# A change to a kernel

A Trainium2 kernel in raw Bass. Each change is traced through the code before it is run; then its result is given, and at the end why.

## The inputs

From the reference program:

~~~python
kernel_name = 'mk_perceiver_d2_seqx_r2_b8dc39'
~~~

The reference program's inputs, by name, type and shape:

~~~text
x: float32 [4, 128, 512]
ctx_1024: float32 [4, 2048, 512]
mask_1_bf0: bool [1]
L0_xattn_W1: float32 [512, 512]
L0_xattn_b1: float32 [512]
L0_xattn_W2: float32 [512, 512]
L0_xattn_b2: float32 [512]
L0_xattn_W3: float32 [512, 512]
L0_attn_beta: float32 [16]
L0_attn_Wq: float32 [512, 512]
L0_attn_bq: float32 [512]
L0_attn_Wk: float32 [512, 512]
L0_attn_bk: float32 [512]
L0_attn_Wv: float32 [512, 512]
L0_attn_bv: float32 [512]
L0_attn_Wo: float32 [512, 512]
L0_attn_bo: float32 [512]
L0_ffn_Wg: float32 [8, 512]
L0_ffn_W1: float32 [8, 1024, 512]
L0_ffn_W2: float32 [8, 1024, 512]
L0_ffn_W3: float32 [8, 512, 1024]
L1_xattn_Wq: float32 [512, 512]
L1_xattn_Wk: float32 [512, 512]
L1_xattn_Wv: float32 [512, 512]
L1_xattn_Wo: float32 [512, 512]
L1_attn_W_qkv: float32 [3072, 512]
L1_attn_b_qkv: float32 [3072]
L1_attn_W_o: float32 [512, 1024]
L1_attn_b_o: float32 [512]
L1_ffn_w1: float32 [2048, 512]
L1_ffn_b1: float32 [2048]
L1_ffn_w2: float32 [512, 2048]
L1_ffn_b2: float32 [512]
~~~

## The kernel

This version passes the check below. Parts that the changes do not touch are left out, as marked.

~~~python
from contextlib import ExitStack
import concourse.bass as bass
from concourse import mybir
from concourse.alu_op_type import AluOpType as ALU
ACT = mybir.ActivationFunctionType
AX = mybir.AxisListType.X
F32 = mybir.dt.float32
F32R = mybir.dt.float32r
BF16 = mybir.dt.bfloat16
P = 128
D = 512
KC = D // P
NB = 4
T = NB * P
SK = 2048
CH = 512
NCH = SK // CH
NE = 8
HE = 1024
UE = HE // P
H0, DH0 = 16, 32
H1, DH1 = 16, 64
DQ = H1 * DH1
FF = 2048
FC = FF // P
KB = 256
MAGIC = 1.5 * 2.0 ** 23
NEG = -3.0e38
AHEAD = 1
LAST = 6
def build(nc, a, out, stages=LAST):
    ctx = ExitStack()
    with ctx:
        def sb(name, shape, dt=F32):
            return ctx.enter_context(nc.sbuf_tensor(name, shape, dt))
        def sem(name):
            return ctx.enter_context(nc.semaphore(name))
        X = sb("X", [P, NB, D])
        Y = sb("Y", [P, NB, D])
        XT = sb("XT", [P, KC, T])
        BI = sb("BI", [P, 8 * KB])
        FA = sb("FA", [P, 104 * KB])
        RA = sb("RA", [P, 64 * KB], F32R)
# ... lines 44 to 46 left out
        ones = sb("ones", [P, P])
# ... lines 48 to 50 left out
        rstd = sb("rstd", [P, NB])
        root = sb("root", [P, NB])
        rtmp = sb("rtmp", [P, NB])
        sm = sb("sm", [P, 256])
        bcol = sb("bcol", [P, 32])
        PS = ctx.enter_context(nc.psum_tensor("PS", [P, 8 * 512], F32))
        TB = (4, 5, 7, 4)
        def bank(i, n=1):
            return PS[:, 512 * i:512 * (i + n)]
        def fa(kb, n):
            return FA[:, kb * KB:(kb + n) * KB]
        def ra(kb, n):
            return RA[:, kb * KB:(kb + n) * KB]
        def v3(ap, n):
            return ap.rearrange("p (a n) -> p a n", a=n)
# ... lines 66 to 81 left out
        NST = 4
# ... lines 83 to 94 left out
        d_wq = v3(fa(80, 8), KC)
        d_ws = [v3(fa(48 + 8 * i, 8), KC) for i in range(2)]
# ... lines 97 to 103 left out
        d_rx = sb("d_rx", [P, D])
# ... lines 105 to 111 left out
        def e_head(g, j):
            return 8 * (g // 2) + 2 * j + g % 2
        def e_place(h):
            return 8 * (h // 8) + 4 * (h % 2) + h % 8 // 2
        e_nm, e_rs, e_ri = g_[:, 0:64], g_[:, 64:128], g_[:, 128:192]
        f_w1 = v3(fa(0, 32), KC)
        f_w2 = v3(fa(32, 32), FC)
        f_w1b = v3(fa(64, 16).bitcast(BF16), KC)
        f_w2b = v3(fa(80, 16).bitcast(BF16), FC)
        f_h = [fa(8 * i, 8) for i in range(2)]
        f_sq = fa(16, 8)
        f_hb = [fa(24 + 4 * i, 4).bitcast(BF16) for i in range(2)]
        f_ht = [v3(fa(32 + 4 * i, 4).bitcast(BF16), FC) for i in range(2)]
        f_yb = v3(fa(40, 4).bitcast(BF16), NB)
        f_yt = v3(fa(44, 4).bitcast(BF16), KC)
        const_ready = sem("const_ready")
        const_step = sem("const_step")
        x_landed = sem("x_landed")
        out_stored = sem("out_stored")
# ... lines 131 to 158 left out
        proj_done = sem("proj_done")
        x_added = sem("x_added")
# ... lines 161 to 188 left out
        c_acc = sem("c_acc")
        dw_landed = [sem(f"d_w{i}_landed") for i in range(4)]
# ... lines 191 to 199 left out
        d_pj = sem("d_pj")
# ... lines 201 to 226 left out
        e_zevd = sem("e_zevd")
        fw_landed = [sem(f"f_w{i}_landed") for i in range(2)]
        fb_landed = sem("f_b_landed")
        f_abs = sem("f_abs")
        f_tot = sem("f_tot")
        f_wq = sem("f_wq")
        f_ybd = sem("f_ybd")
        f_yt_t = sem("f_yt_t")
        f_ytd = sem("f_ytd")
        f_m1 = sem("f_m1")
        f_hd = sem("f_hd")
        f_gel = sem("f_gel")
        f_hsq = sem("f_hsq")
        f_hbd = sem("f_hbd")
        f_t = sem("f_t")
        f_htd = sem("f_htd")
        f_m2 = sem("f_m2")
        block = ctx.enter_context(nc.Block())
        @block.sync
        def _(sp):
# ... lines 247 to 250 left out
            for b in range(NB):
                for c in range(NCH):
                    if b:
                        sp.wait_ge(a_s, 4 * (b - 1) + c + 1)
                    sp.dma_start(a_ct[c], a["ctx_t"][NCH * b + c]).then_inc(act_landed[c], 16)
                if b == 0:
                    sp.wait_ge(a_q, 4)
# ... lines 258 to 262 left out
            if stages >= 2:
# ... lines 264 to 267 left out
                for i, name in enumerate(("l0a_bq", "l0a_bk", "l0a_bv", "l0a_bo")):
                    sp.dma_start(BI[:, D * i:D * (i + 1)], a[name].partition_broadcast(P)).then_inc(bb_landed, 16)
                sp.dma_start(sm[:, 64:80], a["beta"].partition_broadcast(P)).then_inc(bb_landed, 16)
            if stages >= 3:
                sp.wait_ge(b_p, 12)
                for u in range(NST):
                    sp.dma_start(c_st[u], a["moe_w"][u]).then_inc(c_landed[u], 16)
                sp.wait_ge(proj_done, 8)
                sp.dma_start(c_wg, a["wgt"]).then_inc(cg_landed, 16)
                with sp.Fori(1, NE * UE // NST) as q:
# ... lines 278 to 280 left out
                            "u p a n -> p u a n")).then_inc(c_landed[j], 16)
            if stages >= 4:
                sp.wait_ge(c_lo3, NE * UE)
                sp.wait_ge(c_acc, NE + AHEAD)
                for i in range(2):
                    sp.dma_start(d_ws[i], a["l1x_w"][1 + i]).then_inc(dw_landed[1 + i], 16)
                sp.dma_start(d_wq, a["l1x_w"][0]).then_inc(dw_landed[0], 16)
                for j in range(2):
                    sp.dma_start(d_st[j], a["ctx_t"][j]).then_inc(d_landed[j], 16)
                with sp.Fori(1, NB * NCH // 2) as q:
                    for j in range(2):
                        sp.wait_ge(d_lo, q * 2 + (j - 1))
                        sp.dma_start(d_st[j].unsqueeze(1), a["ctx_t"][bass.ds(q * 2 + j, 1)].rearrange(
                            "u p a n -> p u a n")).then_inc(d_landed[j], 16)
                sp.wait_ge(d_s, 4 * H0 * NB + AHEAD)
                sp.dma_start(d_wo, a["l1x_w"][3]).then_inc(dw_landed[3], 16)
            if stages >= 5:
                sp.wait_ge(d_lo, NB * NCH)
                sp.dma_start(e_w[0], a["l1a_w"][0]).then_inc(ew_landed[0], 16)
                sp.wait_ge(proj_done, 12)
                for i in range(1, 3):
                    sp.dma_start(e_w[i], a["l1a_w"][i]).then_inc(ew_landed[i], 16)
                sp.dma_start(BI[:, 0:DQ], a["l1a_bv"].partition_broadcast(P)).then_inc(eb_landed, 16)
                sp.dma_start(BI[:, DQ:DQ + D], a["l1a_bo"].partition_broadcast(P)).then_inc(eb_landed, 16)
                sp.wait_ge(e_pj, 8)
                sp.dma_start(e_wo, a["l1a_wo"]).then_inc(ew_landed[3], 16)
            if stages >= 6:
                sp.wait_ge(proj_done, 16)
                sp.dma_start(f_w1, a["w1t_f"]).then_inc(fw_landed[0], 16)
                sp.dma_start(f_w2, a["w2t_f"]).then_inc(fw_landed[1], 16)
                sp.wait_ge(x_added, 16)
                sp.dma_start(BI[:, :], a["l1f_b1"].partition_broadcast(P)).then_inc(fb_landed, 16)
                sp.dma_start(d_rx[:, :], a["l1f_b2"].partition_broadcast(P)).then_inc(fb_landed, 16)
            sp.wait_ge(x_added, 4 * stages if stages < 3 else 4 * (stages - 1))
            if stages == 3:
                sp.wait_ge(c_acc, NE + AHEAD)
            sp.dma_start(out.rearrange("b p d -> p b d"), X[:, :, :]).then_inc(out_stored, 16)
            sp.wait_ge(out_stored, 16)
        @block.gpsimd
        def _(pool):
            pool.memset(ident[:, :], 0.0).then_inc(const_step, 1)
            pool.memset(caus[:, :], 0.0).then_inc(const_step, 1)
            pool.memset(ones[:, :], 1.0).then_inc(const_ready, 1)
            for e in range(NE):
                pool.memset(rev8[:, e:e + 1], float(NE - e)).then_inc(const_ready, 1)
            pool.wait_ge(const_step, 2)
            pool.affine_select(out=ident[:, :], in_=ident[:, :], compare_op=ALU.not_equal, fill=1.0, base=0,
                               pattern=[[-1, P]], channel_multiplier=1).then_inc(const_step, 1)
            pool.affine_select(out=caus[:, :], in_=caus[:, :], compare_op=ALU.is_ge, fill=NEG, base=0,
                               pattern=[[1, P]], channel_multiplier=-1).then_inc(const_ready, 1)
            pool.wait_ge(const_step, 3)
            pool.tensor_copy(identb[:, :], ident[:, :]).then_inc(const_ready, 1)
            if stages >= 4:
                pool.wait_ge(c_acc, NE + AHEAD)
                pool.memset(fa(96, 8), 0.0).then_inc(d_zero, 1)
                pool.wait_ge(d_zero, 1)
                pool.wait_ge(d_qev, 4)
                with pool.Fori(0, NB) as b:
                    pool.wait_ge(d_s, b * (4 * H0) + AHEAD)
                    for j in range(4):
                        dst = d_qz.rearrange("p (g j) n -> p g j n", j=4)[32 * j:32 * j + 32, :, j, :]
                        pool.tensor_copy(dst, Y[32 * j:32 * j + 32, :, bass.ds(b * P, P)]).then_inc(d_qzd, 1)
        N_CONST = 1 + NE + 2
        @block.tensor
        def _(pe):
            for signal in (c_h, c_y, d_s):
                pe.sem_inc(signal, AHEAD)
            def turn_tokens(n):
                for t in range(NB):
                    pe.wait_ge(ln_done, NB * n + t + 1)
                    for c in range(KC):
                        last = pe.transpose(bank(c)[:, P * t:P * (t + 1)], Y[:, t, P * c:P * (c + 1)], ident[:, :])
                last.then_inc(ln_turned, 1)
            def wait_xt(n):
                pe.wait_ge(xt_act, 2 * n + 2)
                pe.wait_ge(xt_dve, 2 * n + 2)
            def gemm(dst, lhs, rhs, k):
                for i in range(k):
                    last = pe.matmul(dst, lhs(i), rhs(i), start=(i == 0), stop=(i == k - 1))
                return last
            def three(dst, k, lh, ll, rh, rl):
                for i in range(k):
                    pe.matmul(dst, lh(i), rh(i), start=(i == 0), stop=False)
                    pe.matmul(dst, lh(i), rl(i), start=False, stop=False)
                    last = pe.matmul(dst, ll(i), rh(i), start=False, stop=(i == k - 1))
                return last
            def turn_out(src, n):
                for t in range(NB):
                    for c in range(KC):
                        last = pe.transpose(bank(c)[:, P * t:P * (t + 1)], src[:, t, P * c:P * (c + 1)], ident[:, :])
                last.then_inc(o_turned, 1)
            def project_out(w, k, src=XT, first=4):
                for t in range(NB):
                    gemm(bank(first + t), lambda i: src[:, i, P * t:P * (t + 1)], lambda i: w[:, i, :], k) \
                        .then_inc(proj_done, 1)
# ... lines 376 to 391 left out
            def a_scores(b):
                for c in range(NCH):
                    pe.wait_ge(act_landed[c], 16 * (b + 1))
                    if b:
                        pe.wait_ge(a_exp, 2 * (b - 1) + 1 + c // 2)
                    gemm(bank(c), lambda i: a_qp[:, i, P * b:P * (b + 1)], lambda i: a_ct[c][:, i, :], KC).then_inc(a_s, 1)
            def a_turn(b):
                for g in range(4):
                    pe.wait_ge(a_exp, 2 * b + 1 + g // 2)
                    if 2 * b + g // 2 > 0:
                        pe.wait_ge(a_pto if g % 2 else a_pte, 2 * b + g // 2)
                    for j in range(4):
                        last = pe.transpose(bank(5 + g % 2)[:, P * j:P * (j + 1)],
                                            a_p[:, CH * g + P * j:CH * g + P * (j + 1)], ident[:, :])
                    last.then_inc(a_t, 1)
# ... lines 407 to 477 left out
                def c_expert(e, final):
                    for j in range(UE):
                        if not (final and j == UE - 1):
                            c_hidden(e * UE, j + 1)
                        if j == 0:
                            pe.wait_ge(c_acc, e + AHEAD)
                        c_out(e * UE + j, j)
# ... lines 485 to 518 left out
                def score(b, h, c):
                    if h:
                        pe.wait_ge(d_exp, b * (4 * H0) + (4 * (h - 1) + c + 1) + AHEAD)
                    pe.matmul(bank(c), d_qz[:, h, :], d_kt[:, h // 4, CH * c:CH * (c + 1)],
                              start=True, stop=True).then_inc(d_s, 1)
# ... lines 524 to 533 left out
                def mix(b, h, g):
                    r, q = 32 * (h % 4), P * (h // 4)
                    pe.wait_ge(d_pto if g % 2 else d_pte, b * (2 * H0) + (2 * h + g // 2 + 1) + AHEAD)
                    for j in range(4):
                        last = pe.matmul(bank(6)[r:r + 32, q:q + P], d_v[:, 4 * g + j, DH0 * h:DH0 * (h + 1)],
                                         d_pt[:, 4 * g + j, :], start=(g == 0 and j == 0),
                                         stop=(g == 3 and j == 3))
                    if g == 3:
                        last.then_inc(d_pv, 1)
                def turn_and_mix(b, h):
                    turn(b, h, 0)
                    turn(b, h, 1)
                    turn(b, h, 2)
                    mix(b, h, 0)
                    turn(b, h, 3)
                    mix(b, h, 1)
                    mix(b, h, 2)
# ... lines 551 to 617 left out
                pe.wait_ge(ew_landed[3], 16)
                project_out(e_wo, 8, src=e_zt, first=4)
            if stages >= 6:
                for i in range(2):
                    pe.wait_ge(f_abs, i + 1)
                    pe.matmul(bank(0)[:, i:i + 1], ones[:, :], sm[:, 200 + i:201 + i], start=True, stop=True) \
                        .then_inc(f_tot, 1)
                pe.wait_ge(f_ybd, 1)
                pe.wait_ge(f_wq, 1)
                yt_ps = [bank(4 + i).bitcast(BF16) for i in range(2)]
                for c in range(KC):
                    for t in range(NB):
                        last = pe.transpose(yt_ps[c // 2][:, 512 * (c % 2) + P * t:512 * (c % 2) + P * (t + 1)],
                                            f_yb[:, t, P * c:P * (c + 1)], identb[:, :])
                last.then_inc(f_yt_t, 1)
                pe.wait_ge(f_ytd, 1)
                def f_up(t):
                    if t >= 2:
                        pe.wait_ge(x_added, 16 + t - 1)
                    for f in range(4):
                        last = gemm(bank(4 * (t % 2) + f), lambda i: f_yt[:, i, P * t:P * (t + 1)],
                                    lambda i: f_w1b[:, i, 512 * f:512 * (f + 1)], KC)
                    last.then_inc(f_m1, 1)
                def f_down(t):
                    o = 4 * (t % 2)
                    pe.wait_ge(f_hbd, t + 1)
                    tp = [bank(o + i).bitcast(BF16) for i in range(2)]
                    for j in range(FC):
                        last = pe.transpose(tp[j // 8][:, P * (j % 8):P * (j % 8 + 1)],
                                            f_hb[t % 2][:, P * j:P * (j + 1)], identb[:, :])
                    last.then_inc(f_t, 1)
                    pe.wait_ge(f_htd, t + 1)
                    gemm(bank(o + 2), lambda i: f_ht[t % 2][:, i, :], lambda i: f_w2b[:, i, :], FC).then_inc(f_m2, 1)
                f_up(0)
                f_up(1)
                f_down(0)
                f_up(2)
                f_down(1)
                f_up(3)
                f_down(2)
                f_down(3)
        @block.scalar
        def _(act):
            for signal in (d_exp, d_pte):
                act.sem_inc(signal, AHEAD)
            def copy(dst, src):
                return act.activation(dst, src, ACT.Copy)
            roots = [0]
            def take_root(t=slice(0, NB)):
                roots[0] += 1
                act.wait_ge(root_asked, roots[0])
                act.activation(root[:, t], rstd[:, t], ACT.Sqrt).then_inc(root_done, 1)
            def xt_chunks(n):
                act.wait_ge(ln_turned, n + 1)
                for c in range(2):
                    copy(XT[:, c, :], bank(c)).then_inc(xt_act, 1)
            def out_chunks(n):
                act.wait_ge(o_turned, n + 1)
                for c in range(2):
                    copy(XT[:, c, :], bank(c)).then_inc(o_act, 1)
            take_root()
            xt_chunks(0)
# ... lines 680 to 721 left out
                def c_split12(before, k):
                    act.wait_ge(c_landed[k % NST], before * (16 // NST) + (16 * (k // NST) + 16))
                    if k:
                        act.wait_ge(c_h, before + (k - 1) + AHEAD)
                    copy(c_wh[k % 2][:, 0:2, :], c_st[k % NST][:, 0:2, :]).then_inc(c_hi12, 1)
# ... lines 727 to 744 left out
                def d_split(b, c):
                    act.wait_ge(d_landed[c % 2], b * 32 + (16 * (c // 2) + 16))
                    if isinstance(b, int) and c < 2:
                        pass
                    else:
                        act.wait_ge(d_pj, b * 32 + (8 * (c - 1)))
                    copy(d_ch[c % 2], d_st[c % 2]).then_inc(d_hi, 1)
# ... lines 752 to 787 left out
                def evac(b, h, g):
                    act.wait_ge(d_t, b * (4 * H0) + (4 * h + g + 1))
                    copy(d_pt[:, 4 * g:4 * g + 4, :], v3(bank(TB[g]), 4)).then_inc(d_pte, 1)
# ... lines 791 to 793 left out
            if stages >= 5:
# ... lines 795 to 797 left out
                for m in range(2):
                    for oc in range(0, 8, 2):
                        n = 8 * m + oc
                        act.wait_ge(e_pj, n + 1)
                        act.activation((e_qt, e_kt)[m][:, oc, :], bank((4 + n) % 8), ACT.Identity,
                                       bias=(bqc, bkc)[m][:, oc:oc + 1]).then_inc(e_eva, 1)
                for i in range(64):
                    act.wait_ge(e_mx, i // 4 + 1)
                    act.activation(e_e[:, i, :], e_e[:, i, :], ACT.Exp, bias=e_nm[:, i:i + 1],
                                   accum_out=e_rs[:, i:i + 1]).then_inc(e_exp, 1)
                act.wait_ge(e_z, 1)
                for i in range(0, 8, 2):
                    copy(e_zt[:, i, :], bank(i)).then_inc(e_zev, 1)
            if stages >= 6:
                take_root()
                take_root()
                for t in range(NB):
                    act.wait_ge(f_hd, t + 1)
                    act.activation(f_h[t % 2], f_h[t % 2], ACT.Gelu).then_inc(f_gel, 1)
                    act.wait_ge(f_gel, t + 1)
                    act.activation(f_sq, f_h[t % 2], ACT.Square, accum_out=sm[:, 216 + t:217 + t]).then_inc(f_hsq, 1)
                    take_root(slice(t, t + 1))
        @block.vector
        def _(v):
            for signal in (c_t, c_gd, c_acc, d_pto, d_o):
                v.sem_inc(signal, AHEAD)
            count = [0]
            def link(ins):
                count[0] += 1
                ins.then_inc(dve, 1)
                v.wait_ge(dve, count[0])
            roots = [0]
            def inverse_root(ins, t=slice(0, NB)):
                roots[0] += 1
                ins.then_inc(root_asked, 1)
                v.wait_ge(root_done, roots[0])
                x, y, z = rstd[:, t], root[:, t], rtmp[:, t]
                link(v.reciprocal(y, y))
                link(v.tensor_tensor(z, y, y, ALU.mult))
                link(v.tensor_tensor(z, z, x, ALU.mult))
                link(v.tensor_scalar(z, z, -0.5, 1.5, ALU.mult, ALU.add))
                link(v.tensor_tensor(x, y, z, ALU.mult))
            def layernorm(n, rms=None):
                for t in range(NB):
                    last = v.bn_stats(st[:, t, :], X[:, t, :])
                link(last)
                for t in range(NB):
                    last = v.bn_aggr(mv[:, t, :], st[:, t, :])
                link(last)
                inverse_root(v.tensor_scalar(rstd[:, :], mv[:, :, 1], 1e-5, None, ALU.add))
                for t in range(NB):
                    last = v.tensor_scalar(Y[:, t, :], X[:, t, :], mv[:, t, 0:1], rstd[:, t:t + 1],
                                           ALU.subtract, ALU.mult)
                    if rms is None:
                        last.then_inc(ln_done, 1)
                if rms is None:
                    return
                link(last)
                for t in range(NB):
                    last = v.bn_stats(st[:, t, :], Y[:, t, :])
                link(last)
                for t in range(NB):
                    last = v.bn_aggr(mv[:, t, :], st[:, t, :])
                link(last)
                link(v.tensor_tensor(rstd[:, :], mv[:, :, 0], mv[:, :, 0], ALU.mult))
                inverse_root(v.scalar_tensor_tensor(rstd[:, :], rstd[:, :], rms, mv[:, :, 1], ALU.add, ALU.add))
                for t in range(NB):
                    v.tensor_scalar(Y[:, t, :], Y[:, t, :], rstd[:, t:t + 1], None, ALU.mult).then_inc(ln_done, 1)
            def xt_chunks(n):
                v.wait_ge(ln_turned, n + 1)
                for c in range(2, 4):
                    v.tensor_copy(XT[:, c, :], bank(c)).then_inc(xt_dve, 1)
            def out_chunks(n):
                v.wait_ge(o_turned, n + 1)
                for c in range(2, 4):
                    v.tensor_copy(XT[:, c, :], bank(c)).then_inc(o_dve, 1)
            def add_projection(n, first=4):
                for t in range(NB):
                    v.wait_ge(proj_done, NB * n + t + 1)
                    v.tensor_tensor(X[:, t, :], X[:, t, :], bank(first + t), ALU.add).then_inc(x_added, 1)
                v.wait_ge(x_added, NB * (n + 1))
# ... lines 879 to 887 left out
            def a_take(b):
                link(v.tensor_tensor(sm[:, 24 + b:25 + b], sm[:, 16 + 2 * b:17 + 2 * b],
                                     sm[:, 17 + 2 * b:18 + 2 * b], ALU.add))
                link(v.reciprocal(sm[:, 28 + b:29 + b], sm[:, 24 + b:25 + b]))
                v.wait_ge(a_pv, 4 * (b + 1))
                v.tensor_scalar(a_ao[:, b, :], bank(4), sm[:, 28 + b:29 + b], None, ALU.mult).then_inc(a_o, 1)
# ... lines 894 to 981 left out
                def over_e(ap):
                    return ap.unsqueeze(2).broadcast_to([P, NB, NE])
# ... lines 984 to 1003 left out
                def c_low12(u, k):
                    v.wait_ge(c_hi12, u + 1)
                    v.tensor_tensor(c_wl[k % 2][:, 0:2, :], c_st[k % NST][:, 0:2, :],
                                    c_wh[k % 2][:, 0:2, :].bitcast(F32), ALU.subtract).then_inc(c_lo12, 1)
                def c_low3(u, k):
                    v.wait_ge(c_hi3, u + 1)
                    v.tensor_tensor(c_wl[k % 2][:, 2, :], c_st[k % NST][:, 2, :],
                                    c_wh[k % 2][:, 2, :].bitcast(F32), ALU.subtract).then_inc(c_lo3, 1)
# ... lines 1012 to 1040 left out
                def d_low(n, s):
                    v.wait_ge(d_hi, n + 1)
                    v.tensor_tensor(d_cl[s], d_st[s], d_ch[s].bitcast(F32), ALU.subtract).then_inc(d_lo, 1)
# ... lines 1044 to 1047 left out
                def evac(b, h, g):
                    v.wait_ge(d_t, b * (4 * H0) + (4 * h + g + 1))
                    v.tensor_copy(d_pt[:, 4 * g:4 * g + 4, :], v3(bank(TB[g]), 4)).then_inc(d_pto, 1)
# ... lines 1051 to 1092 left out
            if stages >= 5:
# ... lines 1094 to 1110 left out
                def e_scale(b):
                    v.wait_ge(e_exp, 16 * (b + 1))
                    link(v.reciprocal(e_ri[:, 16 * b:16 * (b + 1)], e_rs[:, 16 * b:16 * (b + 1)]))
                    for f in range(2):
                        v4 = e_v[:, b, D * f:D * (f + 1)].rearrange("p (j q d) -> p j q d", j=4, q=2)
                        ri = e_ri[:, 16 * b + 8 * f:16 * b + 8 * f + 8].rearrange("p (q j) -> p j q", q=2)
                        last = v.tensor_tensor(v4, v4, ri.unsqueeze(3).broadcast_to([P, 4, 2, DH1]), ALU.mult)
                    last.then_inc(e_vs, 1)
                for g in range(16):
# ... lines 1120 to 1123 left out
                    v.wait_ge(e_m, g + 1)
                    v.tensor_reduce(e_nm[:, 4 * g:4 * g + 4], eg, AX, ALU.max, negate=True).then_inc(e_mx, 1)
                    if g % 4 == 1 and g > 4:
                        e_scale(g // 4 - 1)
# ... lines 1128 to 1130 left out
                    v.tensor_copy(e_zt[:, i, :], bank(i)).then_inc(e_zevd, 1)
                add_projection(3)
            if stages >= 6:
                n1 = float(D * FF)
                for i in range(2):
                    v.wait_ge(fw_landed[i], 16)
                    v.tensor_reduce(sm[:, 200 + i:201 + i], fa(32 * i, 32), AX, ALU.add,
                                    apply_absolute_value=True).then_inc(f_abs, 1)
                v.wait_ge(f_tot, 2)
                link(v.tensor_scalar(sm[:, 240:242], bank(0)[:, 0:2], 1.0 / n1, 1e-5, ALU.mult, ALU.max))
                link(v.reciprocal(sm[:, 242:244], sm[:, 240:242]))
                for i in range(2):
                    w, wb = fa(32 * i, 32), fa(64 + 16 * i, 16).bitcast(BF16)
                    link(v.tensor_scalar(w, w, sm[:, 242 + i:243 + i], MAGIC, ALU.mult, ALU.add))
                    link(v.tensor_scalar(w, w, MAGIC, 1.0, ALU.subtract, ALU.min))
                    last = v.tensor_scalar(wb, w, -1.0, None, ALU.max)
                    if i == 0:
                        link(last)
                last.then_inc(f_wq, 1)
                layernorm(5, rms=1e-5)
                v.wait_ge(ln_done, 24)
                link(v.tensor_reduce(sm[:, 212:216], Y[:, :, :], AX, ALU.max, apply_absolute_value=True))
                def quant(m, dq, dqs, y, dst, r, n):
                    link(v.tensor_scalar(m, m, 1e-5, None, ALU.max))
                    link(v.reciprocal(dq, m))
                    link(v.tensor_scalar(dq, dq, 127.0, None, ALU.mult))
                    for t in range(len(y)):
                        if r is None:
                            link(v.tensor_scalar(y[t], y[t], dq[:, t:t + 1], None, ALU.mult))
                        else:
                            link(v.tensor_scalar(y[t], y[t], r, dq[:, t:t + 1], ALU.mult, ALU.mult))
                        link(v.tensor_scalar(y[t], y[t], 127.0, -128.0, ALU.min, ALU.max))
                        link(v.tensor_scalar(dst[t], y[t], MAGIC, MAGIC, ALU.add, ALU.subtract))
                    link(v.tensor_scalar(dqs, m, 1.0 / 127.0, sm[:, 240 + n:241 + n], ALU.mult, ALU.mult))
                quant(sm[:, 212:216], sm[:, 220:224], sm[:, 224:228], [Y[:, t, :] for t in range(NB)],
                      [f_yb[:, t, :] for t in range(NB)], None, 0)
                v.wait_ge(fb_landed, 32)
                v.tensor_copy(sm[:, 228:229], sm[:, 224:225]).then_inc(f_ybd, 1)
                v.wait_ge(f_yt_t, 1)
                for i in range(2):
                    last = v.tensor_copy(f_yt[:, 2 * i:2 * i + 2, :], v3(bank(4 + i).bitcast(BF16), 2))
                last.then_inc(f_ytd, 1)
                for t in range(NB):
                    last = v.tensor_tensor(X[:, t, :], X[:, t, :], d_rx[:, :], ALU.add)
                link(last)
                def f_take(t):
                    v.wait_ge(f_m1, t + 1)
                    if t >= 2:
                        v.wait_ge(f_hbd, t - 1)
                    v.scalar_tensor_tensor(f_h[t % 2], bank(4 * (t % 2), 4), sm[:, 224 + t:225 + t], BI[:, :],
                                           ALU.mult, ALU.add).then_inc(f_hd, 1)
                def f_quant(t):
                    hm, r = sm[:, 232 + t:233 + t], rstd[:, t:t + 1]
                    v.wait_ge(f_gel, t + 1)
                    link(v.tensor_reduce(hm, f_h[t % 2], AX, ALU.max, apply_absolute_value=True))
                    v.wait_ge(f_hsq, t + 1)
                    inverse_root(v.tensor_scalar(r, sm[:, 216 + t:217 + t], 1.0 / FF, 1e-5, ALU.mult, ALU.add), slice(t, t + 1))
                    link(v.tensor_tensor(hm, hm, r, ALU.mult))
                    quant(hm, sm[:, 244 + t:245 + t], sm[:, 248 + t:249 + t], [f_h[t % 2]], [f_hb[t % 2]], r, 1)
                    v.tensor_copy(sm[:, 252 + t:253 + t], sm[:, 248 + t:249 + t]).then_inc(f_hbd, 1)
                def f_turn(t):
                    v.wait_ge(f_t, t + 1)
                    o = 4 * (t % 2)
                    for i in range(2):
                        last = v.tensor_copy(f_ht[t % 2][:, 8 * i:8 * i + 8, :], v3(bank(o + i).bitcast(BF16), 8))
                    last.then_inc(f_htd, 1)
                def f_add(t):
                    v.wait_ge(f_m2, t + 1)
                    v.scalar_tensor_tensor(X[:, t, :], bank(4 * (t % 2) + 2), sm[:, 248 + t:249 + t], X[:, t, :],
                                           ALU.mult, ALU.add).then_inc(x_added, 1)
                f_take(0)
                f_take(1)
                for t in range(NB):
                    f_quant(t)
                    f_turn(t)
                    f_add(t)
                    if t + 2 < NB:
                        f_take(t + 2)
def kernel(**inputs):
    import numpy as np
    import concourse.bacc as bacc
    from concourse.bass_utils import run_bass_kernel_spmd
    a = {k: np.asarray(v) for k, v in inputs.items()}
    def rows(w):
        return np.ascontiguousarray(w.reshape(-1, P, w.shape[1]).transpose(1, 0, 2))
    def columns(v):
        return v.reshape(-1, P).T
    c = a["ctx_1024"].reshape(NB * NCH, CH, D)
    qkv = a["L1_attn_W_qkv"].reshape(DQ, 3, D)
    bqkv = a["L1_attn_b_qkv"].reshape(DQ, 3)
    ins = {
        "x": a["x"],
        "ctx_n": c.reshape(NB * NCH, 4, P, D).transpose(0, 2, 1, 3),
        "ctx_t": c.transpose(0, 2, 1).reshape(NB * NCH, KC, P, CH).transpose(0, 2, 1, 3),
        "w1t": rows(a["L0_xattn_W1"].T), "w2n": rows(a["L0_xattn_W2"]), "w3t": rows(a["L0_xattn_W3"].T),
        "bcols": np.concatenate([columns(a["L0_xattn_b1"]), columns(a["L0_xattn_b2"]), columns(bqkv[:, 0]),
                                 columns(bqkv[:, 1]), np.zeros((P, 8), np.float32)], axis=1),
        "beta": a["L0_attn_beta"],
        "l0a_w": np.stack([rows(a[f"L0_attn_W{n}"].T) for n in "qkvo"]),
        "l0a_bq": a["L0_attn_bq"], "l0a_bk": a["L0_attn_bk"], "l0a_bv": a["L0_attn_bv"], "l0a_bo": a["L0_attn_bo"],
        "wgt": rows(a["L0_ffn_Wg"].T),
        "moe_w": np.stack([
            a["L0_ffn_W1"].reshape(NE * UE, P, KC, P).transpose(0, 3, 2, 1).reshape(NE * UE, P, D),
            a["L0_ffn_W2"].reshape(NE * UE, P, KC, P).transpose(0, 3, 2, 1).reshape(NE * UE, P, D),
            a["L0_ffn_W3"].reshape(NE, D, UE, P).transpose(0, 2, 3, 1).reshape(NE * UE, P, D)], axis=2),
        "l1x_w": np.stack([rows(a[f"L1_xattn_W{n}"].T) for n in "qkvo"]),
        "l1a_w": np.stack([rows(qkv[:, i].T) for i in range(3)]),
        "l1a_bv": bqkv[:, 2], "l1a_bo": a["L1_attn_b_o"], "l1a_wo": rows(a["L1_attn_W_o"].T),
        "w1t_f": rows(a["L1_ffn_w1"].T), "w2t_f": rows(a["L1_ffn_w2"].T),
        "l1f_b1": a["L1_ffn_b1"], "l1f_b2": a["L1_ffn_b2"],
    }
    nc = bacc.Bacc("TRN2", target_bir_lowering=False, num_devices=1)
    arrays, aps = {}, {}
    for name, v in ins.items():
        v = np.ascontiguousarray(v)
        arrays[f"in_{name}"] = v
        aps[name] = nc.dram_tensor(f"in_{name}", v.shape, mybir.dt.from_np(v.dtype), kind="ExternalInput").ap()
    out = nc.dram_tensor("out_x", (NB, P, D), F32, kind="ExternalOutput").ap()
    build(nc, aps, out)
    r = run_bass_kernel_spmd(nc, [arrays], core_ids=[0])
    return r.results[0]["out_x"]
~~~

## The check

Each version is built for the chip and then run in the instruction-level simulator with its race detector on. The run must end, and the outputs must be finite and agree with the reference within bounds. A version can fail by a data race, a semaphore race, a deadlock, NaN or inf, wrong values, a read of memory that it has not written, or a refusal by the build. The simulator fills memory that was never written with NaN and refuses most reads of bytes that still belong to an earlier tile.

## Change 1, to the kernel above

~~~diff
--- before.py
+++ after.py
@@ -114,16 +114,24 @@
         def e_place(h):
             return 8 * (h // 8) + 4 * (h % 2) + h % 8 // 2
         e_nm, e_rs, e_ri = g_[:, 0:64], g_[:, 64:128], g_[:, 128:192]
-        f_w1 = v3(fa(0, 32), KC)
-        f_w2 = v3(fa(32, 32), FC)
-        f_w1b = v3(fa(64, 16).bitcast(BF16), KC)
-        f_w2b = v3(fa(80, 16).bitcast(BF16), FC)
-        f_h = [fa(8 * i, 8) for i in range(2)]
-        f_sq = fa(16, 8)
-        f_hb = [fa(24 + 4 * i, 4).bitcast(BF16) for i in range(2)]
-        f_ht = [v3(fa(32 + 4 * i, 4).bitcast(BF16), FC) for i in range(2)]
-        f_yb = v3(fa(40, 4).bitcast(BF16), NB)
-        f_yt = v3(fa(44, 4).bitcast(BF16), KC)
+        QC = 2048
+        NQ = D * FF // P // QC
+        q_w = [fa(31 + 32 * i, 32) for i in range(2)]
+        q_abs, q_acc = fa(95, 4), fa(99, 4)
+        q_all = v3(fa(95, 1), P)
+        q_st = [fa(95 + 4 * i, 4).bitcast(BF16) for i in range(2)]
+        wq = nc.dram_tensor("ternary_weights", (2, P, NQ * QC), BF16, kind="Internal").ap()
+        wsum = nc.dram_tensor("weight_sums", (P, 2), F32, kind="Internal").ap()
+        f_wb = [ra(16 * i, 16).bitcast(BF16) for i in range(2)]
+        f_w1b, f_w2b = v3(f_wb[0], KC), v3(f_wb[1], FC)
+        f_h = [fa(8 * i, 8) for i in range(NB)]
+        f_sq = fa(32, 8)
+        f_hb = [fa(40 + 4 * i, 4).bitcast(BF16) for i in range(2)]
+        f_ht = [v3(fa(48 + 4 * i, 4).bitcast(BF16), FC) for i in range(2)]
+        f_yb = v3(fa(56, 4).bitcast(BF16), NB)
+        f_yt = v3(fa(60, 4).bitcast(BF16), KC)
+        f_b1 = fa(96, 8)
+        wmean = sm[:, 240:242]
         const_ready = sem("const_ready")
         const_step = sem("const_step")
         x_landed = sem("x_landed")
@@ -227,9 +235,11 @@
         e_zevd = sem("e_zevd")
         fw_landed = [sem(f"f_w{i}_landed") for i in range(2)]
         fb_landed = sem("f_b_landed")
-        f_abs = sem("f_abs")
-        f_tot = sem("f_tot")
-        f_wq = sem("f_wq")
+        q_landed = [sem(f"q_w{i}_landed") for i in range(3)]
+        q_step = sem("q_step")
+        q_sums = sem("q_sums")
+        q_stored = [sem(f"q_stored{i}") for i in range(2)]
+        q_done = sem("q_done")
         f_ybd = sem("f_ybd")
         f_yt_t = sem("f_yt_t")
         f_ytd = sem("f_ytd")
@@ -237,8 +247,12 @@
         f_hd = sem("f_hd")
         f_gel = sem("f_gel")
         f_hsq = sem("f_hsq")
+        f_ready = sem("f_ready")
+        f_hr = sem("f_hr")
+        f_hc = sem("f_hc")
         f_hbd = sem("f_hbd")
         f_t = sem("f_t")
+        f_hta = sem("f_hta")
         f_htd = sem("f_htd")
         f_m2 = sem("f_m2")
         block = ctx.enter_context(nc.Block())
@@ -282,6 +296,8 @@
             if stages >= 4:
                 sp.wait_ge(c_lo3, NE * UE)
                 sp.wait_ge(c_acc, NE + AHEAD)
+                if stages >= 6:
+                    sp.wait_ge(q_done, 1)
                 for i in range(2):
                     sp.dma_start(d_ws[i], a["l1x_w"][1 + i]).then_inc(dw_landed[1 + i], 16)
                 sp.dma_start(d_wq, a["l1x_w"][0]).then_inc(dw_landed[0], 16)
@@ -305,12 +321,16 @@
                 sp.wait_ge(e_pj, 8)
                 sp.dma_start(e_wo, a["l1a_wo"]).then_inc(ew_landed[3], 16)
             if stages >= 6:
-                sp.wait_ge(proj_done, 16)
-                sp.dma_start(f_w1, a["w1t_f"]).then_inc(fw_landed[0], 16)
-                sp.dma_start(f_w2, a["w2t_f"]).then_inc(fw_landed[1], 16)
-                sp.wait_ge(x_added, 16)
-                sp.dma_start(BI[:, :], a["l1f_b1"].partition_broadcast(P)).then_inc(fb_landed, 16)
+                sp.dma_start(f_b1, a["l1f_b1"].partition_broadcast(P)).then_inc(fb_landed, 16)
                 sp.dma_start(d_rx[:, :], a["l1f_b2"].partition_broadcast(P)).then_inc(fb_landed, 16)
+                sp.wait_ge(d_pj, 8 * NCH * NB)
+                for i in range(2):
+                    sp.dma_start(f_wb[i], wq[i]).then_inc(fw_landed[i], 16)
+                for t in range(NB):
+                    sp.wait_ge(x_added, 16 + t + 1)
+                    sp.dma_start(out[t], X[:, t, :]).then_inc(out_stored, 16)
+                sp.wait_ge(out_stored, 16 * NB)
+                return
             sp.wait_ge(x_added, 4 * stages if stages < 3 else 4 * (stages - 1))
             if stages == 3:
                 sp.wait_ge(c_acc, NE + AHEAD)
@@ -330,6 +350,60 @@
                                pattern=[[1, P]], channel_multiplier=-1).then_inc(const_ready, 1)
             pool.wait_ge(const_step, 3)
             pool.tensor_copy(identb[:, :], ident[:, :]).then_inc(const_ready, 1)
+            if stages >= 6:
+                pool.wait_ge(proj_done, 8)
+                steps = [0]
+                def q_link(ins):
+                    steps[0] += 1
+                    ins.then_inc(q_step, 1)
+                    pool.wait_ge(q_step, steps[0])
+                def q_load(k):
+                    i, part = k // NQ, slice(QC * (k % NQ), QC * (k % NQ + 1))
+                    src = a[("w1t_f", "w2t_f")[i]].rearrange("p a n -> p (a n)")
+                    pool.dma_start(q_w[i][:, part], src[:, part]).then_inc(q_landed[k % 3], 16)
+                half = QC // 2
+                for k in range(3):
+                    q_load(k)
+                for k in range(2 * NQ):
+                    pool.wait_ge(q_landed[k % 3], 16 * (k // 3 + 1))
+                    for f in range(2):
+                        o = QC * (k % NQ) + half * f
+                        w = q_w[k // NQ][:, o:o + half]
+                        first = k % NQ == 0 and f == 0
+                        q_link(pool.scalar_tensor_tensor(q_acc if first else q_abs, w, -1.0, w, ALU.mult, ALU.max))
+                        if not first:
+                            q_link(pool.tensor_tensor(q_acc, q_acc, q_abs, ALU.add))
+                    if k + 3 < 2 * NQ:
+                        q_load(k + 3)
+                    if k % NQ == NQ - 1:
+                        n, i = half // 2, k // NQ
+                        while n:
+                            dst = q_acc[:, 0:n] if n > 1 else sm[:, 200 + i:201 + i]
+                            q_link(pool.tensor_tensor(dst, q_acc[:, 0:n], q_acc[:, n:2 * n], ALU.add))
+                            n //= 2
+                pool.dma_start(wsum, sm[:, 200:202]).then_inc(q_sums, 16)
+                pool.wait_ge(q_sums, 16)
+                pool.dma_start(fa(95, 1), wsum.rearrange("p i -> (p i)").partition_broadcast(P)).then_inc(q_sums, 16)
+                pool.wait_ge(q_sums, 32)
+                n = P // 2
+                while n:
+                    q_link(pool.tensor_tensor(q_all[:, 0:n, :], q_all[:, 0:n, :], q_all[:, n:2 * n, :], ALU.add))
+                    n //= 2
+                q_link(pool.tensor_scalar(wmean, q_all[:, 0, :], 1.0 / (D * FF), 1e-5, ALU.mult, ALU.max))
+                pool.tensor_scalar(sm[:, 204:206], wmean, 0.5, None, ALU.mult)
+                q_link(pool.tensor_scalar(sm[:, 206:208], wmean, -0.5, None, ALU.mult))
+                for k in range(2 * NQ):
+                    i, part = k // NQ, slice(QC * (k % NQ), QC * (k % NQ + 1))
+                    if k >= 2:
+                        pool.wait_ge(q_stored[k % 2], 16 * (k // 2))
+                    w = q_w[i][:, part]
+                    q_link(pool.tensor_scalar(q_st[k % 2], w, sm[:, 204 + i:205 + i], 1.0, ALU.is_gt, ALU.subtract))
+                    q_link(pool.scalar_tensor_tensor(q_st[k % 2], w, sm[:, 206 + i:207 + i], q_st[k % 2],
+                                                     ALU.is_ge, ALU.add))
+                    pool.dma_start(wq[i][:, part], q_st[k % 2]).then_inc(q_stored[k % 2], 16)
+                for i in range(2):
+                    pool.wait_ge(q_stored[i], 16 * NQ)
+                pool.sem_inc(q_done, 1)
             if stages >= 4:
                 pool.wait_ge(c_acc, NE + AHEAD)
                 pool.memset(fa(96, 8), 0.0).then_inc(d_zero, 1)
@@ -618,12 +692,7 @@
                 pe.wait_ge(ew_landed[3], 16)
                 project_out(e_wo, 8, src=e_zt, first=4)
             if stages >= 6:
-                for i in range(2):
-                    pe.wait_ge(f_abs, i + 1)
-                    pe.matmul(bank(0)[:, i:i + 1], ones[:, :], sm[:, 200 + i:201 + i], start=True, stop=True) \
-                        .then_inc(f_tot, 1)
                 pe.wait_ge(f_ybd, 1)
-                pe.wait_ge(f_wq, 1)
                 yt_ps = [bank(4 + i).bitcast(BF16) for i in range(2)]
                 for c in range(KC):
                     for t in range(NB):
@@ -631,31 +700,35 @@
                                             f_yb[:, t, P * c:P * (c + 1)], identb[:, :])
                 last.then_inc(f_yt_t, 1)
                 pe.wait_ge(f_ytd, 1)
-                def f_up(t):
+                pe.wait_ge(fw_landed[0], 16)
+                for t in range(NB):
                     if t >= 2:
-                        pe.wait_ge(x_added, 16 + t - 1)
+                        pe.wait_ge(f_hd, t - 1)
                     for f in range(4):
                         last = gemm(bank(4 * (t % 2) + f), lambda i: f_yt[:, i, P * t:P * (t + 1)],
                                     lambda i: f_w1b[:, i, 512 * f:512 * (f + 1)], KC)
                     last.then_inc(f_m1, 1)
-                def f_down(t):
-                    o = 4 * (t % 2)
+                pe.wait_ge(fw_landed[1], 16)
+                pe.wait_ge(f_hd, NB)
+                def f_turn(t):
                     pe.wait_ge(f_hbd, t + 1)
-                    tp = [bank(o + i).bitcast(BF16) for i in range(2)]
+                    tp = [bank(4 * (t % 2) + i).bitcast(BF16) for i in range(2)]
                     for j in range(FC):
                         last = pe.transpose(tp[j // 8][:, P * (j % 8):P * (j % 8 + 1)],
                                             f_hb[t % 2][:, P * j:P * (j + 1)], identb[:, :])
                     last.then_inc(f_t, 1)
+                def f_down(t):
+                    pe.wait_ge(f_hta, t + 1)
                     pe.wait_ge(f_htd, t + 1)
-                    gemm(bank(o + 2), lambda i: f_ht[t % 2][:, i, :], lambda i: f_w2b[:, i, :], FC).then_inc(f_m2, 1)
-                f_up(0)
-                f_up(1)
-                f_down(0)
-                f_up(2)
-                f_down(1)
-                f_up(3)
-                f_down(2)
-                f_down(3)
+                    if t >= 2:
+                        pe.wait_ge(x_added, 16 + t - 1)
+                    gemm(bank(4 * (t % 2) + 2), lambda i: f_ht[t % 2][:, i, :], lambda i: f_w2b[:, i, :], FC) \
+                        .then_inc(f_m2, 1)
+                f_turn(0)
+                for t in range(NB):
+                    if t + 1 < NB:
+                        f_turn(t + 1)
+                    f_down(t)
         @block.scalar
         def _(act):
             for signal in (d_exp, d_pte):
@@ -813,10 +886,32 @@
                 take_root()
                 for t in range(NB):
                     act.wait_ge(f_hd, t + 1)
-                    act.activation(f_h[t % 2], f_h[t % 2], ACT.Gelu).then_inc(f_gel, 1)
+                    act.activation(f_h[t], f_h[t], ACT.Gelu).then_inc(f_gel, 1)
                     act.wait_ge(f_gel, t + 1)
-                    act.activation(f_sq, f_h[t % 2], ACT.Square, accum_out=sm[:, 216 + t:217 + t]).then_inc(f_hsq, 1)
-                    take_root(slice(t, t + 1))
+                    act.activation(f_sq, f_h[t], ACT.Square, accum_out=sm[:, 216 + t:217 + t]).then_inc(f_hsq, 1)
+                    act.wait_ge(f_hsq, t + 1)
+                take_root()
+                def f_scale(t):
+                    act.activation(f_h[t], f_h[t], ACT.Copy, scale=rstd[:, t:t + 1]).then_inc(f_hr, 1)
+                def f_integer(t):
+                    act.wait_ge(f_hc, t + 1)
+                    if t >= 2:
+                        act.wait_ge(f_t, t - 1)
+                    act.activation(f_hb[t % 2], f_h[t], ACT.Copy, bias=-MAGIC).then_inc(f_hbd, 1)
+                def f_copy(t):
+                    act.wait_ge(f_t, t + 1)
+                    if t >= 2:
+                        act.wait_ge(f_m2, t - 1)
+                    copy(f_ht[t % 2][:, 0:8, :], v3(bank(4 * (t % 2)).bitcast(BF16), 8)).then_inc(f_hta, 1)
+                act.wait_ge(f_ready, 1)
+                f_scale(0)
+                for t in range(NB):
+                    if t + 1 < NB:
+                        f_scale(t + 1)
+                    f_integer(t)
+                    if t:
+                        f_copy(t - 1)
+                f_copy(NB - 1)
         @block.vector
         def _(v):
             for signal in (c_t, c_gd, c_acc, d_pto, d_o):
@@ -1131,81 +1226,66 @@
                     v.tensor_copy(e_zt[:, i, :], bank(i)).then_inc(e_zevd, 1)
                 add_projection(3)
             if stages >= 6:
-                n1 = float(D * FF)
-                for i in range(2):
-                    v.wait_ge(fw_landed[i], 16)
-                    v.tensor_reduce(sm[:, 200 + i:201 + i], fa(32 * i, 32), AX, ALU.add,
-                                    apply_absolute_value=True).then_inc(f_abs, 1)
-                v.wait_ge(f_tot, 2)
-                link(v.tensor_scalar(sm[:, 240:242], bank(0)[:, 0:2], 1.0 / n1, 1e-5, ALU.mult, ALU.max))
-                link(v.reciprocal(sm[:, 242:244], sm[:, 240:242]))
-                for i in range(2):
-                    w, wb = fa(32 * i, 32), fa(64 + 16 * i, 16).bitcast(BF16)
-                    link(v.tensor_scalar(w, w, sm[:, 242 + i:243 + i], MAGIC, ALU.mult, ALU.add))
-                    link(v.tensor_scalar(w, w, MAGIC, 1.0, ALU.subtract, ALU.min))
-                    last = v.tensor_scalar(wb, w, -1.0, None, ALU.max)
-                    if i == 0:
-                        link(last)
-                last.then_inc(f_wq, 1)
                 layernorm(5, rms=1e-5)
                 v.wait_ge(ln_done, 24)
                 link(v.tensor_reduce(sm[:, 212:216], Y[:, :, :], AX, ALU.max, apply_absolute_value=True))
-                def quant(m, dq, dqs, y, dst, r, n):
+                def int8_scale(m, dq, dqs, n):
                     link(v.tensor_scalar(m, m, 1e-5, None, ALU.max))
                     link(v.reciprocal(dq, m))
+                    v.tensor_scalar(dqs, m, 1.0 / 127.0, wmean[:, n:n + 1], ALU.mult, ALU.mult)
                     link(v.tensor_scalar(dq, dq, 127.0, None, ALU.mult))
-                    for t in range(len(y)):
-                        if r is None:
-                            link(v.tensor_scalar(y[t], y[t], dq[:, t:t + 1], None, ALU.mult))
-                        else:
-                            link(v.tensor_scalar(y[t], y[t], r, dq[:, t:t + 1], ALU.mult, ALU.mult))
-                        link(v.tensor_scalar(y[t], y[t], 127.0, -128.0, ALU.min, ALU.max))
-                        link(v.tensor_scalar(dst[t], y[t], MAGIC, MAGIC, ALU.add, ALU.subtract))
-                    link(v.tensor_scalar(dqs, m, 1.0 / 127.0, sm[:, 240 + n:241 + n], ALU.mult, ALU.mult))
-                quant(sm[:, 212:216], sm[:, 220:224], sm[:, 224:228], [Y[:, t, :] for t in range(NB)],
-                      [f_yb[:, t, :] for t in range(NB)], None, 0)
+                int8_scale(sm[:, 212:216], sm[:, 220:224], sm[:, 224:228], 0)
+                for t in range(NB):
+                    last = v.tensor_scalar(Y[:, t, :], Y[:, t, :], sm[:, 220 + t:221 + t], 127.0, ALU.mult, ALU.min)
+                link(last)
+                link(v.tensor_scalar(Y[:, :, :], Y[:, :, :], -128.0, MAGIC, ALU.max, ALU.add))
+                v.tensor_scalar(f_yb, Y[:, :, :], MAGIC, None, ALU.subtract).then_inc(f_ybd, 1)
                 v.wait_ge(fb_landed, 32)
-                v.tensor_copy(sm[:, 228:229], sm[:, 224:225]).then_inc(f_ybd, 1)
+                for t in range(NB):
+                    last = v.tensor_tensor(X[:, t, :], X[:, t, :], d_rx[:, :], ALU.add)
+                link(last)
                 v.wait_ge(f_yt_t, 1)
                 for i in range(2):
                     last = v.tensor_copy(f_yt[:, 2 * i:2 * i + 2, :], v3(bank(4 + i).bitcast(BF16), 2))
                 last.then_inc(f_ytd, 1)
-                for t in range(NB):
-                    last = v.tensor_tensor(X[:, t, :], X[:, t, :], d_rx[:, :], ALU.add)
-                link(last)
                 def f_take(t):
                     v.wait_ge(f_m1, t + 1)
+                    v.scalar_tensor_tensor(f_h[t], bank(4 * (t % 2), 4), sm[:, 224 + t:225 + t], f_b1,
+                                           ALU.mult, ALU.add).then_inc(f_hd, 1)
+                def f_max(t):
+                    v.wait_ge(f_gel, t + 1)
+                    return v.tensor_reduce(sm[:, 232 + t:233 + t], f_h[t], AX, ALU.max, apply_absolute_value=True)
+                f_take(0)
+                for t in range(1, NB):
+                    f_take(t)
+                    f_max(t - 1)
+                link(f_max(NB - 1))
+                v.wait_ge(f_hsq, NB)
+                inverse_root(v.tensor_scalar(rstd[:, :], sm[:, 216:220], 1.0 / FF, 1e-5, ALU.mult, ALU.add))
+                link(v.tensor_tensor(sm[:, 232:236], sm[:, 232:236], rstd[:, :], ALU.mult))
+                v.sem_inc(f_ready, 1)
+                int8_scale(sm[:, 232:236], sm[:, 244:248], sm[:, 248:252], 1)
+                def f_round(t):
+                    v.wait_ge(f_hr, t + 1)
+                    link(v.tensor_scalar(f_h[t], f_h[t], sm[:, 244 + t:245 + t], 127.0, ALU.mult, ALU.min))
+                    v.tensor_scalar(f_h[t], f_h[t], -128.0, MAGIC, ALU.max, ALU.add).then_inc(f_hc, 1)
+                def f_copy(t):
+                    v.wait_ge(f_t, t + 1)
                     if t >= 2:
-                        v.wait_ge(f_hbd, t - 1)
-                    v.scalar_tensor_tensor(f_h[t % 2], bank(4 * (t % 2), 4), sm[:, 224 + t:225 + t], BI[:, :],
-                                           ALU.mult, ALU.add).then_inc(f_hd, 1)
-                def f_quant(t):
-                    hm, r = sm[:, 232 + t:233 + t], rstd[:, t:t + 1]
-                    v.wait_ge(f_gel, t + 1)
-                    link(v.tensor_reduce(hm, f_h[t % 2], AX, ALU.max, apply_absolute_value=True))
-                    v.wait_ge(f_hsq, t + 1)
-                    inverse_root(v.tensor_scalar(r, sm[:, 216 + t:217 + t], 1.0 / FF, 1e-5, ALU.mult, ALU.add), slice(t, t + 1))
-                    link(v.tensor_tensor(hm, hm, r, ALU.mult))
-                    quant(hm, sm[:, 244 + t:245 + t], sm[:, 248 + t:249 + t], [f_h[t % 2]], [f_hb[t % 2]], r, 1)
-                    v.tensor_copy(sm[:, 252 + t:253 + t], sm[:, 248 + t:249 + t]).then_inc(f_hbd, 1)
-                def f_turn(t):
-                    v.wait_ge(f_t, t + 1)
-                    o = 4 * (t % 2)
-                    for i in range(2):
-                        last = v.tensor_copy(f_ht[t % 2][:, 8 * i:8 * i + 8, :], v3(bank(o + i).bitcast(BF16), 8))
-                    last.then_inc(f_htd, 1)
+                        v.wait_ge(f_m2, t - 1)
+                    v.tensor_copy(f_ht[t % 2][:, 8:16, :], v3(bank(4 * (t % 2) + 1).bitcast(BF16), 8)).then_inc(f_htd, 1)
                 def f_add(t):
                     v.wait_ge(f_m2, t + 1)
                     v.scalar_tensor_tensor(X[:, t, :], bank(4 * (t % 2) + 2), sm[:, 248 + t:249 + t], X[:, t, :],
                                            ALU.mult, ALU.add).then_inc(x_added, 1)
-                f_take(0)
-                f_take(1)
-                for t in range(NB):
-                    f_quant(t)
-                    f_turn(t)
-                    f_add(t)
-                    if t + 2 < NB:
-                        f_take(t + 2)
+                f_round(0)
+                for t in range(NB):
+                    if t + 1 < NB:
+                        f_round(t + 1)
+                    f_copy(t)
+                    if t:
+                        f_add(t - 1)
+                f_add(NB - 1)
 def kernel(**inputs):
     import numpy as np
     import concourse.bacc as bacc
~~~

### Trace

1. Hunks in order.
 - Names: `q_w` = fa(31..63) and fa(63..95), `q_abs`/`q_acc` = fa(95..99)/fa(99..103), `q_all`, `q_st`, DRAM `wq` and `wsum`, `f_wb` in RA 0..32, four `f_h` in fa(0..32), `f_sq` 32, `f_hb` 40..48, `f_ht` 48..56, `f_yb` 56, `f_yt` 60, `f_b1` fa(96,8), `wmean` sm[240:242].
 - Semaphores: `f_abs`, `f_tot`, `f_wq` go; `q_*`, `f_ready`, `f_hr`, `f_hc`, `f_hta` come.
 - SP: a `q_done` gate before the `d_ws` load; earlier bias loads; weights from `wq`; output stored per block.
 - Pool: mean and ternary quantization of both weights.
 - PE: the sum matmuls go; all ups first, then turns and downs.
 - ACT and DVE: the work per block is divided between them.

2. Shapes. NQ = 512·2048/128/2048 = 4. `q_w[i]` is 32·256 = 8192 fp32, four parts of 2048. `q_st` is 1024 fp32 words, so 2048 bf16. `f_wb[i]` is 4096 words, so 8192 bf16, which equals `wq[i]`. `q_all` is 256 words as [128, 2]. All agree. FA ends at 104 and `q_acc` at 103, so no tensor grows.

3. Pool loads. k=0,1,2 go out first; `q_load(k + 3)` follows the wait for `16 * (k // 3 + 1)`. For k=0, q_landed[0] is at 16 before load 3 raises it to 32; k=7 waits for 48 on q_landed[1], from loads 1, 4 and 7. One DMA per semaphore is in flight, so an early partial count cannot pass for another's.

4. Sums. For k=0, f=0, |w| goes to `q_acc`; later halves go through `q_abs`, each linked. The tree runs n=512 to 1 and the last trip writes sm[200+i]. The k=4 first half rewrites `q_acc` after that linked read. `wsum` is stored, q_sums 16 is met, then 256 values are broadcast to fa(95,1) and 32 is met. The halving over 128 rows ends at row 0, so the two totals stand in every partition before `wmean` is formed.

5. Does the unlinked `pool.tensor_scalar(sm[:, 204:206], ...)` leave a stale read? The Trainium skill (GPSIMD engine) says consecutive Pool instructions are not a barrier between cores, and that each core goes on to the next after its own share. This read takes the same partitions, and the link on the 206:208 instruction completes only after every core has passed both. Closed.

6. Ternary values. (w > m/2) − 1 gives 0 or −1; adding (w ≥ −m/2) gives 1, 0, −1; ties give 0, as the old round to even did. Store reuse: k=2 waits for 16 on q_stored[0]; k=7 waits for 48 on q_stored[1]; the end waits for 64 on both. `q_done` follows those waits, so `wq` has landed before any reader.

7. Do the Pool's FA writes meet other users? The Pool waits for `proj_done` 8, after stage 2's PE work. The `q_done` gate stands before `d_ws` (48..64), `d_wq` and the `d_st` loads, so stage 4's consumers cannot start earlier. The `fa(96,8)` memset comes later on the Pool's own queue, after `q_stored`. Stage 3's FA layout is left out; the odd start at 31 suits a layout that ends there, but this is not shown. No cycle arises: SP has issued all its stage 3 loads before waiting on `q_done`, and the Pool needs only `proj_done` 8.

8. `f_b1` and `d_rx` load without `x_added` 16. The preceding `sp.wait_ge(e_pj, 8)` follows all stage 4 scores in PE order, so `d_qz` in fa(96,8) has been read. The visible `d_rx` name belongs to stage 4, whose DVE work precedes the stage 5 layernorm that feeds `e_pj`. Stage 5's FA map is left out. `BI` is no longer overwritten.

9. `f_wb` overwrites RA 0..32 after `d_pj` 128 (8·4·4) and `e_pj` 8. The `d_split` formula, 32 per batch, confirms 128 as the total. Whether stage 5 holds anything in RA lies in left-out lines.

10. `wmean` on DVE: the Pool linked its write, then came `q_done`, SP, the stage 4 loads, and DVE's waits downstream of them. The order is transitive. Roots: ACT has two `take_root` calls plus one; DVE has two in `layernorm(5, rms=1e-5)` plus one. They match.

11. Input quantization: multiply/min, link, max/add MAGIC, link, subtract into `f_yb`. FA 56..60 is free because `add_projection(3)` waited for `proj_done` 16. The `dqs` write is followed by a link on a later instruction of the same queue before its use.

12. Up matmuls. t=0 uses banks 0..3. t=1 uses 4..7 after `f_ytd`, so DVE has read banks 4 and 5. t=2 waits for `f_hd` 1, t=3 for 2: the earlier group has been taken. Then `f_hd` 4 precedes every turn. DVE's `f_max(t-1)` reads alongside Square, which only reads `f_h`. ACT's in-place scaling waits for `f_ready`, which follows the linked maxima and `rstd`.

13. ACT legality: one `ACT.Copy` has `scale=rstd[:, t:t + 1]`, the other the immediate `bias=-MAGIC`, and each is func(scale·in + bias); the skill's ScalarE page allows immediates and per-partition operands. The subtraction is exact and integers up to 128 fit bf16.

14. Down pipeline, by hand. PE: turn0, turn1, down0, turn2, down1, turn3, down2, down3. turn2 reuses banks 0 and 1 after down0 met `f_hta` 1 and `f_htd` 1. down2 rewrites bank 2 after `x_added` 17, and down3 rewrites bank 6 after 18. `f_hb[0]` is rewritten at t=2 after `f_t` 1; `f_ht[0]` after `f_m2` 1 on both engines. ACT copies bank 0 or 4, DVE bank 1 or 5, so no bank is shared.

15. Could this cycle? ACT: scale0, scale1, int0, scale2, int1, copy0, scale3, int2, copy1, int3, copy2, copy3. DVE: round0, round1, copy0, round2, copy1, add0, round3, copy2, add1, copy3, add2, add3. down0 needs copy0 on both, which need only turn0. turn2 needs int2, which needs round2 and turn0. DVE's add0 needs down0, already fed. turn3 needs int3, after round3. down3 needs add1, which needs down1. It drains.

16. Output: `out[t]` waits for `x_added` 17..20, and the end waits for 64 over four stores.

17. Weighing: no printed line gives a fault. The riskiest new access is the Pool's early use of fa(31..103) beside stage 3; on the later side `sp.wait_ge(q_done, 1)` closes it, on the earlier side `pool.wait_ge(proj_done, 8)`. The left-out stage 3 and stage 5 maps remain the doubt. The forecast is a pass.

Verdict before the run: it passes the check (chance of passing: 77 in 100).

### Result

The version was refused by the build.

~~~text
ValueError: I-265: Engine Pool is invalid for TensorScalarPtr instruction. Must be DVE. A scalar_tensor_tensor runs only on the Vector engine (DVE), and the compiler refuses the program. Use nc.vector.scalar_tensor_tensor
  line 1329, in kernel: build(nc, aps, out)
  line 339, in build: @block.gpsimd
  line 373, in _: q_link(pool.scalar_tensor_tensor(q_acc if first else q_abs, w, -1.0, w, ALU.mult, ALU.max))
~~~

## Trying a fix

The message refuses `pool.scalar_tensor_tensor` at line 373 of the built file: that operation runs only on the Vector engine. It is traced through `@block.gpsimd` at line 339 and `build` at line 1329. The change put the absolute value max(-w, w) on the Pool through it, so the build stopped before any event order or arithmetic mattered. The same slip stands in the quantization loop, where the second operation compares `w` with the negative threshold and adds `q_st[k % 2]`; it would be refused next. A repair has to form both results from operations the Pool can take, in dependent steps with a link between them. Moving them to DVE would abandon the Pool's separate preparation. `tensor_scalar` followed by `tensor_tensor` keeps it, and the weight part can hold the second comparison, since nothing reads that part afterwards.

~~~diff
--- before.py
+++ after.py
@@ -371,5 +371,7 @@
                         w = q_w[k // NQ][:, o:o + half]
                         first = k % NQ == 0 and f == 0
-                        q_link(pool.scalar_tensor_tensor(q_acc if first else q_abs, w, -1.0, w, ALU.mult, ALU.max))
+                        mag = q_acc if first else q_abs
+                        q_link(pool.tensor_scalar(mag, w, -1.0, None, ALU.mult))
+                        q_link(pool.tensor_tensor(mag, mag, w, ALU.max))
                         if not first:
                             q_link(pool.tensor_tensor(q_acc, q_acc, q_abs, ALU.add))
@@ -399,6 +401,6 @@
                     w = q_w[i][:, part]
                     q_link(pool.tensor_scalar(q_st[k % 2], w, sm[:, 204 + i:205 + i], 1.0, ALU.is_gt, ALU.subtract))
-                    q_link(pool.scalar_tensor_tensor(q_st[k % 2], w, sm[:, 206 + i:207 + i], q_st[k % 2],
-                                                     ALU.is_ge, ALU.add))
+                    q_link(pool.tensor_scalar(w, w, sm[:, 206 + i:207 + i], None, ALU.is_ge))
+                    q_link(pool.tensor_tensor(q_st[k % 2], q_st[k % 2], w, ALU.add))
                     pool.dma_start(wq[i][:, part], q_st[k % 2]).then_inc(q_stored[k % 2], 16)
                 for i in range(2):
~~~

Both refused calls become linked pairs with the same values: negation then maximum, and comparison then addition. `q_link` counts each added instruction itself, and no space is added. Overwriting `w` is safe because its first comparison has completed and each part is used once. The new risks are the add of a bf16 and an fp32 input, and the Pool's acceptance of these comparisons. The build hid every runtime fault, and the left-out stage 3 and stage 5 maps still weigh on the odds. Chance of passing: 72 in 100.

The patched version was refused by the build.

~~~text
AssertionError: tensor_tensor on nc.gpsimd: max with in0 dt.float32, in1 dt.float32 and out dt.float32 has no Pool-engine datapath: with a floating-point out the Pool engine runs only pow, or add, subtract and mult on floating-point inputs (neuron-cc: NCC_IBIR766 "the Pool engine only supports pow/add/subtract/mult for float TensorTensor", or NCC_IXCG966 / NCC_IXCG083 when in0 is a 32- or 64-bit integer); use nc.vector.tensor_tensor
  line 1331, in kernel: build(nc, aps, out)
  line 339, in build: @block.gpsimd
  line 375, in _: q_link(pool.tensor_tensor(mag, mag, w, ALU.max))
~~~

### A second try, on top of the first

The run shows that the first refusal is gone, and that the first patch fell short: its own second instruction is refused. The message names line 375, `pool.tensor_tensor(mag, mag, w, ALU.max)`, with three float32 operands. With a floating-point output the Pool runs only pow, or add, subtract and mult, between two tensors, so maximum has no datapath there. The absolute value therefore needs a tensor-with-tensor step out of that list. Twice max(w, 0) minus w gives 2w - w = w for a positive weight and 0 - w for a negative one, exactly, since doubling is exact. The maximum and the doubling use constants and fit one `tensor_scalar`; the subtraction is permitted. This needs no second buffer. The other patched pair already uses add on floating-point inputs, and the sums in the change use add as well.

~~~diff
--- before.py
+++ after.py
@@ -372,6 +372,6 @@
                         first = k % NQ == 0 and f == 0
                         mag = q_acc if first else q_abs
-                        q_link(pool.tensor_scalar(mag, w, -1.0, None, ALU.mult))
-                        q_link(pool.tensor_tensor(mag, mag, w, ALU.max))
+                        q_link(pool.tensor_scalar(mag, w, 0.0, 2.0, ALU.max, ALU.mult))
+                        q_link(pool.tensor_tensor(mag, mag, w, ALU.subtract))
                         if not first:
                             q_link(pool.tensor_tensor(q_acc, q_acc, q_abs, ALU.add))
~~~

The refused maximum is now a `tensor_scalar` operation with a constant, and the remaining tensor pair is a permitted subtraction. The result is exactly the magnitude, and buffers, links and counts stay as they were. What remains unproved is the Pool's acceptance of `max`, `is_gt` and `is_ge` in `tensor_scalar`, the mixed bf16 and fp32 add, and every runtime overlap with stages 3 and 5, whose maps are left out. No printed line contradicts them. Chance of passing: 73 in 100.

The patched version passed the check.

The pass confirms that both replaced operations build on the Pool and give right values; the patched version was not run on a chip. The patch cures the fault for the check and gives up no part of the change. The first try's "Both refused calls" is wrong: the build had named only the magnitude call. Its "each part is used once" is wrong too: the sum loop reads every part of `w` first. The overwrite is safe all the same, because each of those reads is linked before the quantization loop starts.

## Why change 1 failed

Two rules decide the case, and both come from the build's messages. `scalar_tensor_tensor` is not a Pool instruction, whatever its operands. The first try met the second rule: a tensor-with-tensor operation that writes floating point on the Pool may be only pow, or add, subtract or mult on floating-point inputs. Before the change these lines did not exist, and the weights were quantized with DVE calls.

On a chip. The build refuses this version, so no program exists and nothing reaches a chip.

The trace in hindsight. Step 4 and step 6 carried the fault past the check. Step 4 wrote "later halves go through `q_abs`, each linked" and step 6 worked out the values of the comparison, both taking it that Pool may issue `scalar_tensor_tensor`. Step 13 checked operand legality for ACT alone, and no step asked it of the Pool instructions.

Step 17's "no printed line gives a fault" is false: both Pool calls of `scalar_tensor_tensor` are printed in the diff. It ranked the overlap in FA as the riskiest access. That looked at timing, while the refusal comes before any program exists.

The printed code gave a cue: the kernel before the change uses `memset`, `affine_select` and `tensor_copy` on Pool, and in its printed lines calls `scalar_tensor_tensor` only as `v.scalar_tensor_tensor`. That shows the call on Pool was new here, not by itself that it is refused. The first try asked the question of the instruction's name and named the comparisons as a risk, but did not ask it of `ALU.max`, and so met that refusal. The wait counts recheck: 48 for k=7 on `q_landed[1]` and 48 on `q_stored[1]` are right.

To carry over. When a change moves arithmetic to Pool, check each instruction's name and its ALU operation against what that engine accepts, not only its shapes and waits. `scalar_tensor_tensor` is refused there, and so is a `tensor_tensor` that writes floating point with any operation but pow, or add, subtract and mult on floating-point inputs; here that was `ALU.max`. In this case `tensor_scalar` with `ALU.max` or `ALU.is_ge` was accepted, and so was `tensor_tensor` with add or subtract.
